# A change to a kernel

A Trainium2 kernel in raw Bass. Each change is traced through the code before it is run; then its result is given, and at the end why.

## The inputs

From the reference program:

~~~python
kernel_name = 'mk_xattn_ffn_d1_seqx_r2_1772a6'
~~~

The reference program's inputs, by name, type and shape:

~~~text
x: float32 [4, 2048, 512]
ctx_1024: float32 [4, 154, 512]
L0_xattn_Wq: float32 [1024, 512]
L0_xattn_Wk: float32 [512, 512]
L0_xattn_Wv: float32 [256, 512]
L0_xattn_Wo: float32 [512, 512]
L0_xattn_lam: float32 []
L0_xattn_g: float32 [512]
L0_ffn_ln1_g: float32 [512]
L0_ffn_ln1_b: float32 [512]
L0_ffn_w1: float32 [2048, 512]
L0_ffn_b1: float32 [2048]
L0_ffn_ln2_g: float32 [2048]
L0_ffn_ln2_b: float32 [2048]
L0_ffn_w2: float32 [512, 2048]
L0_ffn_b2: float32 [512]
~~~

## The kernel

This version passes the check below. Parts that the changes do not touch are left out, as marked.

~~~python
import math
from contextlib import ExitStack
import concourse.bass as bass
from concourse import mybir
F32 = mybir.dt.float32
F16 = mybir.dt.float16
ALU = mybir.AluOpType
ACT = mybir.ActivationFunctionType
AX = mybir.AxisListType
P = 128
D = 512
KD = D // P
BATCH, T, S = 4, 2048, 154
H, KV, DH = 16, 8, 32
HID = 2048
JH = HID // P
TB = 512
TT = TB // P
NBLK = BATCH * T // TB
BLK_PER_BATCH = T // TB
UNITS = 2 * H
KUNITS = 2 * KV
QM = UNITS * DH // P
UPT = P // DH
SR = S - P
SPAD = P + DH
STK = 3 * DH
STKM = STK + 3
MSCALE = 64.0
WSCALE = 256.0
LOG_PSCALE = math.log(1024.0)
VSCALE = 16.0
VC = DH + 1
EPS = 1e-5
LAMBDA_INIT = 0.8 - 0.6 * math.exp(-0.3 * 12)
UPB = 3
TBLK = -(-UNITS // UPB)
NT = TT * TBLK
# ... lines 39 to 45 stand in the diff
LN1_ROWS_AT = {2: (0,), 3: (1,), 4: (2,), 5: (3,)}
X_HI_AT = {6: (0,), 7: (1,), 8: (2,), 9: (3,)}
X_LO_AT = {7: (0,), 8: (1,), 9: (2,), 10: (3,)}
def tokens(text):
    return [(w[0], int(w[1:])) for w in text.split()]
PE_PROLOGUE = tokens("x0 q0 q1 q2 a0 q3 m0 q4 m1 q5 t0 t1 m2 q6 t2 m3 q7 t3 m4 t4 t5 m5 t6 t7 m6 t8 t9 m7 t10 t11 m8 t12 t13 "
                     "m9 t14 t15 m10 n0")
DVE_PROLOGUE = tokens("x0 a0 t0 t1 t2 t3 m0 t4 t5 m1 t6 t7 m2 t8 m3 t9 t10 m4 t11 m5 t12 t13 m6 t14 t15 m7 m8 m9 m10 n0 n1")
ACT_PROLOGUE = tokens("x0 q0 q1 a0 q2 s0 q3 q4 q5 t0 t1 q6 t2 q7 t3 t4 t5 t6 t7 t8 t9 t10 t11 t12 t13 t14 t15")
POOL_PROLOGUE = tokens("q0 q1 p0 q2 q3 p1 q4 q5 p2 q6 q7 p3")
FIRST = tokens("r1 w0 s0 b0 w1 s1 x1 w2 v0 w3 s2 q0 w4 v1 w5 s3 w6 v2 w7 s4 q1 t0 w8 v3 w9 s5 q2 w10 v4 s6 t1 w11 v5 s7 q3 w12 v6 t2 "
               "w13 v7 w14 w15")
ROUNDED_AHEAD, SIGNS_AHEAD = 3, 2
ROUNDER = 1.5 * 2.0 ** 23
# ... lines 60 to 72 left out
def maxima_beside(j):
    first = sum(MAXIMA_AT[:j])
    return list(range(first, first + MAXIMA_AT[j]))
def wait(eng, sem, c, per, k):
    if isinstance(c, int) and c * per + k <= 0:
        return
    eng.wait_ge(sem, c * per + k)
# ... lines 80 to 84 left out
def build(nc, x, ctx, wq, wk, wv, wo, lam, g, ln1_g, ln1_b, w1, b1, ln2_g, ln2_b, w2, b2, out):
    x_blk = x.rearrange("b t d -> (b t) d").rearrange("(c s p) d -> c p s d", s=TT, p=P)
    out_blk = out.rearrange("b t d -> (b t) d").rearrange("(c s p) d -> c p s d", s=TT, p=P)
    k_store = nc.dram_tensor("k_store", (STKM, KUNITS, BATCH, SPAD), F16, kind="Internal").ap()
    v_store = nc.dram_tensor("v_store", (BATCH, P, 2 * (KV * DH + QM // 2 * P)), F16, kind="Internal").ap()
    VM = KV * DH
    with ExitStack() as es:
        def sb(name, shape, dt):
            return es.enter_context(nc.sbuf_tensor(name, shape, dt))
        def sem(name):
            return es.enter_context(nc.semaphore(name))
        ps = es.enter_context(nc.psum_tensor("ps", [P, 8, 512], F32))
        B_SREST, B_Q, B_O, B_L = 4, 5, 6, 7
# ... lines 98 to 110 left out
        wqT_hi, wqT_lo = sb("wqT_hi", [P, KD, 2 * H * DH], F16), sb("wqT_lo", [P, KD, 2 * H * DH], F16)
        woT_hi, woT_lo = sb("woT_hi", [P, KD, D], F16), sb("woT_lo", [P, KD, D], F16)
        w1T, w2T = sb("w1T", [P, KD, HID], F16), sb("w2T", [P, JH, D], F16)
        ident, ident16 = sb("ident", [P, P], F32), sb("ident16", [P, P], F16)
# ... lines 115 to 117 left out
        neglam = sb("neglam", [P, 1], F32)
        vec_src = [(b1, JH), (ln2_g, JH), (ln2_b, JH), (g, KD), (ln1_g, KD), (ln1_b, KD)]
        NV = sum(n for _, n in vec_src)
        vec_cols = sb("vec_cols", [P, NV], F32)
        vec_at = [sum(n for _, n in vec_src[:i]) for i in range(len(vec_src))]
# ... lines 123 to 127 left out
        b1ln16 = sb("b1ln16", [P, KD, 2], F16)
        g2_row, out_const = sb("g2_row", [P, D], F32), sb("out_const", [P, D], F32)
        k_att = sb("k_att", [P, KUNITS, SPAD], F16)
        MR = QM // 2 * UPT
        v_att = sb("v_att", [P, KV * (VC + DH) + MR * (VC + DH)], F16)
# ... lines 133 to 136 left out
        stack_raw = sb("stack_raw", [P, UNITS * TB // 2], F32)
        stack = stack_raw[:].bitcast(F16).rearrange("p (u t) -> p u t", u=UNITS)
# ... lines 139 to 145 left out
        ARENA = 2 * 5 * TB + 3 * TT * D + JH * TB - TT * D
# ... lines 147 to 152 left out
        probs_raw = part(2 * 5 * TB)
        probs = probs_raw.rearrange("p (b n t) -> p b n t", b=2, n=5)
        x_in = probs_raw[:, 0:TT * D].rearrange("p (s d) -> p s d", s=TT)
        negmax = probs_raw[:, 6 * TB:6 * TB + TT * UNITS].rearrange("p (t u) -> p t u", t=TT)
        negmax16 = probs_raw[:, 6 * TB + TT * UNITS:6 * TB + TT * (UNITS + P // 2)].bitcast(F16).rearrange(
            "p (t e u) -> p t e u", t=TT, u=UNITS)
        def x_split(tt):
            at = 4 * TB + tt * D if tt < 2 else 8 * TB + (tt - 2) * D
            return probs_raw[:, at:at + D].bitcast(F16).rearrange("p (e d) -> p e d", e=2)
        xrows16 = part(KD * TB).bitcast(F16).rearrange("p (e k t) -> p e k t", e=2, k=KD)
        x_res_raw = part(TT * D)
        x_res = x_res_raw.rearrange("p (s d) -> p s d", s=TT)
        gg_raw = part(JH * TB)
        gg16 = gg_raw.bitcast(F16).rearrange("p (j e t) -> p j e t", j=JH, e=2)
        q32 = sb("q32", [P, 2, TB], F32)
        p16 = sb("p16", [P, 2, 5, TB], F16)
        p16_raw = p16[:].rearrange("p a b t -> p (a b t)").bitcast(F32)
# ... lines 170 to 181 stand in the diff
        cut16 += TT * KD * 6
        l_inv = attn_raw[:, cut16:cut16 + 2 * TT * UPT].rearrange("p (e b u) -> p e b u", e=2, b=2)
        cut16 += 2 * TT * UPT
        attn_mv = attn_raw[:, cut16:cut16 + 2 * TT].rearrange("p (t s) -> p t s", t=TT)
        attn_meansq = attn_raw[:, cut16 + 2 * TT:cut16 + 3 * TT]
        xhat = attn_raw[:, 0:TT * D].rearrange("p (s d) -> p s d", s=TT)
        gelu_t = attn_raw[:, 0:NG * TB].rearrange("p (b t) -> p b t", b=NG)
        gsq_t = attn_raw[:, NG * TB:2 * NG * TB].rearrange("p (b t) -> p b t", b=NG)
        acc = attn_raw[:, 2 * NG * TB:(2 * NG + 2) * TB].rearrange("p (e t) -> p e t", e=2)
        row_words = sb("row_words", [P, TB // 2], F32)
        negmaxT = row_words[0:2 * UNITS, 0:TB // 2].bitcast(F16)
        signs = attn_raw[:, 0:8 * TB].bitcast(F16).rearrange("p (n t) -> p n t", n=16)
        sign_first = g2_row[:].bitcast(F16).rearrange("p (n t) -> p n t", n=2)
        k16 = attn_raw[:, 0:KV * BATCH * SPAD // 2].bitcast(F16).rearrange(
            "p (m e b s) -> p m e b s", m=KUNITS // UPT, e=2, b=BATCH)
        vec_rows = row_words[0:NV, 0:P]
        v_new = [attn_raw[:, at:at + 3 * TB // 2] for at in (6 * TB, 15 * TB // 2, 0, 3 * TB // 2)]
        v_first, v_second = attn_raw[:, 6 * TB:], attn_raw[:, 0:3 * TB]
        bias_sums = attn_raw[:, 8 * TB:8 * TB + 4 * JH].rearrange("p (e j) -> p e j", e=2)
        krows, kshift = k_att[0:2], k_att[0:3]
        stack_ones = p16[0:UNITS, 1, 4, :]
        ln2_16 = sb("ln2_16", [P, 2, 2, JH], F16)
# ... lines 204 to 213 left out
        s_ident0, s_ident, s_consts = sem("ident_zero"), sem("ident_ready"), sem("consts_ready")
        s_vec, s_vect, s_vecc = sem("vectors_loaded"), sem("vectors_transposed"), sem("vectors_copied")
        s_w = [sem(f"ffn_weights_loaded{n}") for n in range(W_PIECES)]
        s_stage = [sem(f"stage_loaded{n}") for n in range(NSTG)]
        s_tile, s_tile_hi, s_tile_out = sem("tile_transposed"), sem("tile_hi"), sem("tile_out")
        s_gcol = sem("g_scaled")
        s_kv, s_k_hi, s_k_lo = sem("kv_product"), sem("k_hi"), sem("k_lo")
        s_kst, s_vst = sem("k_stored"), [sem(f"v_stored{b}") for b in range(BATCH)]
        s_krst, s_vhi, s_vnew = sem("key_rows_stored"), sem("v_scaled_and_hi"), sem("v_new")
        s_vones, s_sones, s_sone_row = sem("v_ones"), sem("stack_ones"), sem("stack_ones_stored")
        s_krows, s_v0 = sem("key_rows"), sem("v_cleared")
        s_aabs = sem("abs_summed_by_scalar")
        s_abs, s_abssum, s_scale = sem("abs_summed"), sem("abs_total"), sem("scale_step")
        s_round, s_sign, s_ternT, s_ternC = (sem(n) for n in (
            "weights_rounded", "sign_ready", "ternary_transposed", "ternary_copied"))
        s_w2 = sem("w2_transposed")
        s_b1ln, s_l2, s_pick, s_lnrow, s_lncopy, s_spread, s_bias, s_rows = (sem(n) for n in (
            "b1ln_split", "ln2_split", "pick_ready", "ln2_product", "ln2_copied", "ln2_spread", "bias_ready", "rows_ready"))
        s_xin, s_xres, s_katt, s_vatt = (sem(n) for n in (
            "x_in_loaded", "x_res_loaded", "k_att_loaded", "v_att_loaded"))
        s_st1, s_ag1, s_var1, s_rstd1, s_xhat1 = (sem(n) for n in (
            "ln1_stats", "ln1_aggr", "ln1_var", "ln1_rstd", "ln1_rows"))
        s_off1 = sem("ln1_offsets")
        s_xt, s_xt_hi, s_xt_lo = sem("x_transposed"), sem("x_hi"), sem("x_lo")
        s_xr_hi, s_xr32, s_xr_lo, s_xd = sem("x_rows_hi"), sem("x_rows_f32"), sem("x_rows_lo"), sem("x_rows_transposed")
        s_q, s_q_hi, s_q_lo = sem("q_product"), sem("q_hi"), sem("q_lo")
        s_pair_seen = sem("q_pair_seen")
        s_qst = [sem("even_pair_stacked"), sem("odd_pair_stacked")]
        s_qst0 = [sem("even_pair_stacked_by_pool"), sem("odd_pair_stacked_by_pool")]
        s_t, s_tmax, s_nmhi, s_nmlo, s_nmt, s_nmc, s_nmst = (sem(n) for n in (
            "row_scores", "row_max", "negmax_hi", "negmax_lo", "negmax_transposed", "negmax_copied", "negmax_stacked"))
        s_s, s_p, s_p_hi, s_r_hi, s_lo_dve, s_lo_pool, s_pv, s_inv, s_norm, s_att = (sem(n) for n in (
# ... lines 246 to 252 stand in the diff
            "out_projected", "mid_ready", "ln2_stats", "ln2_aggr", "ln2_var", "ln2_rstd", "ln2_rows"))
        s_ht, s_ht_hi, s_ht_lo = sem("h_transposed"), sem("h_hi"), sem("h_lo")
        s_f1, s_gelu, s_gsq, s_gg_hi, s_gg_lo, s_acc = (sem(n) for n in (
            "hidden", "gelu", "gelu_square", "gelu_hi", "gelu_lo", "gelu_summed"))
        s_f2, s_sums, s_gln, s_rstd4, s_const = (sem(n) for n in (
            "ffn_out", "gelu_sums", "gelu_ln_step", "gelu_rstd", "const_added"))
        s_stored = [sem(f"out_stored{tt}") for tt in range(TT)]
        s_gstep, s_gscaled = sem("gelu_ln_small_step"), sem("gelu_ln_scaled")
        tiles = [(ctx[b, r:r + n, :], n, "ctx", (b, r)) for b in range(BATCH) for r, n in ((0, P), (P, SR))]
        tiles += [(wk[r * P:(r + 1) * P, :], P, "wk", r) for r in range(D // P)]
        tiles += [(wv[r * P:(r + 1) * P, :], P, "wv", r) for r in range(VM // P)]
        tiles += [(wo[r * P:(r + 1) * P, :], P, "wo", r) for r in range(KD)]
        tiles += [(wq[r * P:(r + 1) * P, :], P, "wq", r) for r in range(QM)]
        N_KV_TILES = 2 * BATCH + D // P + VM // P
# ... lines 267 to 276 left out
        def wait_stacked(engine, c, odd, pairs):
            if c:
                engine.wait_ge(s_qst[odd], QDMA + QDMA * QM // 4 * (c - 1) + QDMA * pairs)
            if c == 0 and pairs:
                engine.wait_ge(s_qst[odd], QDMA // 2 * pairs)
            if c < 2 and c + pairs:
                engine.wait_ge(s_qst0[odd], QDMA if c else QDMA // 2 * pairs)
        def values_beside(n):
            return [b for b in range(BATCH) if T_VALUES + b == n]
        def rest_values(b, i):
            rows = slice(DH * i, DH * i + SR)
            part = ps[rows, 6 + b % 2, VM:2 * VM].rearrange("p (m e d) -> p m e d", e=2, d=DH)[:, :, i // 2, :]
            hi, lo = (v_new[b][rows, VM:].bitcast(F16).rearrange(
                "p (h m e d) -> p h m e d", h=2, e=UPT, d=DH)[:, h, :, i, :] for h in range(2))
            return part, hi, lo
        def main_values(b):
            hi, lo = (v_new[b][:, 0:VM].bitcast(F16)[:, h * VM:(h + 1) * VM] for h in range(2))
# ... lines 294 to 322 left out
        def sign_tile(n):
            if n < JH:
                return signs[:, (n + 8) % 16]
            return natural(n - 2)[0].bitcast(F16)[:, 0:D] if n >= JH + 2 else sign_first[:, n - JH]
        block = es.enter_context(nc.Block())
        @block.sync
        def _(sp):
            def setup():
                for n, (src, rows, _, _) in enumerate(tiles):
# ... lines 332 to 334 left out
                    if n == VEC_AT:
                        for at, (src, n_rows) in zip(vec_at, vec_src):
                            sp.dma_start(vec_rows[at:at + n_rows, :], src.rearrange("(k p) -> k p", p=P)).then_inc(s_vec, 16)
                        sp.dma_start(neglam[:], lam.rearrange("(a b) -> a b", a=1).broadcast_to([P, 1])).then_inc(s_vec, 16)
# ... lines 339 to 354 left out
                sp.dma_start(k_att[0:STKM], k_store[:, :, b, :]).then_inc(s_katt, 16)
            def load_values(b):
                if b:
                    wait(sp, s_pv, b * BLK_PER_BATCH, QM, 0)
                hi, lo, rest_hi, rest_lo = (v_store[b][:, n0:n1] for n0, n1 in (
                    (0, VM), (VM, 2 * VM), (2 * VM, 2 * VM + MR * DH), (2 * VM + MR * DH, 2 * VM + 2 * MR * DH)))
                sp.dma_start(v_main[:, :, 0:DH], hi.rearrange("p (h d) -> p h d", d=DH)).then_inc(s_vatt, 16)
                sp.dma_start(v_main_lo, lo.rearrange("p (h d) -> p h d", d=DH)).then_inc(s_vatt, 16)
                sp.dma_start(v_rest.rearrange("p m i c -> p (m i) c")[:, :, 0:DH],
                             rest_hi.rearrange("p (h d) -> p h d", d=DH)).then_inc(s_vatt, 16)
                sp.dma_start(v_rest_lo.rearrange("p m i d -> p (m i d)"), rest_lo).then_inc(s_vatt, 16)
            def load_x_in(c):
                if c <= 2:
                    wait(sp, s_xt, c, TT, 0)
                else:
                    wait(sp, s_xr_lo, c - 2, TT, 0)
                if c >= 2:
                    wait(sp, s_pv, c - 1, QM, 0)
                sp.dma_start(x_in if c >= 2 else x_in0, x_blk[c]).then_inc(s_xin, 16)
            def transpose_ternary(n):
                sp.wait_ge(s_sign, n + 1)
                sp.dma_start_transpose(ternary_out(n)[0], sign_tile(n)).then_inc(s_w2, 16)
            def load_x_res(c, tt):
                if c:
                    wait(sp, s_stored[tt], c, 16, 0)
                sp.dma_start(x_res[:, tt, :], x_blk[c][:, tt, :]).then_inc(s_xres, 16)
            def stack_queries(c, p, before):
                wait(sp, s_q_lo, c, QM, 2 * p + 2)
                if before is not None:
                    sp.sem_inc(s_pair_seen, 1)
                    wait(sp, s_s, before, 2 * QM, 4 * p + 4)
                for i in range(UPT if c else UPT // 2):
                    slots = stack[:, PAIR * p:PAIR * (p + 1), :].rearrange("p (n i) t -> p n i t", n=2)
                    for c3, e in enumerate((0, 1, 0)):
                        sp.dma_start(slots[DH * c3:DH * c3 + DH, :, i, :],
                                     q_pair[p % 2][DH * i:DH * i + DH, :, e, :]).then_inc(s_qst[p % 2], 16)
            def transpose_rows(c):
                wait(sp, s_q, c - 1, QM, QM)
                for tt in range(TT):
# ... lines 394 to 399 stand in the diff
                    sp.dma_start(stack[STK + e:STK + e + 1, :, :],
                                 negmaxT[UNITS * e:UNITS * (e + 1), :]).then_inc(s_nmst, 16)
            def store(c, tt):
                wait(sp, s_out, c, TT, tt + 1)
                sp.dma_start(out_blk[c][:, tt, :], x_res[:, tt, :]).then_inc(s_stored[tt], 16)
            def iteration(i):
                if i:
                    store(i - 1, 0)
                    for tt in range(1, TT):
                        store(i - 1, tt)
                        load_x_res(i, tt - 1)
                    load_x_res(i, TT - 1)
                if i == 0:
# ... lines 413 to 418 stand in the diff
                if i + 2 < NBLK:
                    load_x_in(i + 2)
# ... lines 421 to 434 stand in the diff
                if p == 1:
                    sp.wait_ge(s_sones, 1)
                    sp.dma_start(stack[STKM - 1:STKM, :, :], stack_ones).then_inc(s_sone_row, 16)
                if p == 0:
                    load_x_in(1)
            sp.wait_ge(s_sign, JH - 2)
            for tt in range(TT):
                load_x_res(0, tt)
            stack_maxima(0)
            for i in range(NBLK):
                iteration(i)
            for tt in range(TT):
                store(NBLK - 1, tt)
            for tt in range(TT):
                sp.wait_ge(s_stored[tt], NBLK * 16)
        @block.gpsimd
        def _(pool):
# ... lines 452 to 457 left out
            def setup():
                pool.memset(ident[:], 0.0).then_inc(s_ident0, 1)
                pool.wait_ge(s_ident0, 1)
                pool.affine_select(out=ident[:], in_=ident[:], compare_op=ALU.not_equal, fill=1.0, base=0,
# ... lines 462 to 469 left out
            def stack_queries(p):
                wait(pool, s_q_lo, 0, QM, 2 * p + 2)
                slots = stack[:, PAIR * p:PAIR * (p + 1), :].rearrange("p (n i) t -> p n i t", n=2)
                for i in range(UPT // 2, UPT):
                    for c3, e in enumerate((0, 1, 0)):
                        pool.dma_start(slots[DH * c3:DH * c3 + DH, :, i, :],
                                       q_pair[p % 2][DH * i:DH * i + DH, :, e, :]).then_inc(s_qst0[p % 2], 16)
            def store_values(b):
                pool.wait_ge(s_vnew, 5 * b + 5)
                pool.dma_start(v_store[b], v_new[b].bitcast(F16)).then_inc(s_vst[b], 16)
# ... lines 480 to 482 left out
            def power_half(c, n):
                cols = slice(n * TT // 2, (n + 1) * TT // 2)
                wait(pool, s_var3, c, 2, n + 1)
                pool.tensor_tensor(rstd[:, 2, cols], var[:, 2, cols], neghalf[:, cols], ALU.pow).then_inc(s_rstd3, 1)
# ... lines 487 to 491 left out
            def probs_lo(c, gi):
                wait(pool, s_p_hi, c, 2 * QM, 2 * gi + 1)
                split = p_split[gi % 2]
                pool.tensor_tensor(split[:, 1, 0:2, :], probs[:, gi % 2, 0:2, :], split[:, 0, 0:2, :],
                                   ALU.subtract).then_inc(s_lo_pool, 1)
# ... lines 497 to 502 left out
            def sum_gelu(c, j):
                wait(pool, s_gsq, c, JH, j + 1)
                if j == 1:
                    wait(pool, s_sums, c, 1, 0)
                    wait(pool, s_pv, c, QM, QM)
# ... lines 508 to 514 left out
            def iteration(i):
                ahead, ahead2 = i < NBLK - 1, i < NBLK - 2
# ... lines 517 to 528 left out
                if ahead:
                    q_lo(i + 1, QATT)
# ... lines 531 to 534 left out
                if ahead:
                    for n in range(QATT + 1, QM):
# ... lines 537 to 544 left out
            for what, n in POOL_PROLOGUE:
                if what == "q":
                    q_lo(0, n)
                elif what == "p":
                    stack_queries(n)
            for i in range(NBLK):
                iteration(i)
            add_constant(NBLK - 1, range(TT))
            power(3, s_gln, s_rstd4, NBLK - 1)
        @block.scalar
        def _(act):
            def setup():
                act.wait_ge(s_consts, 1)
                for n, (_, rows, kind, at) in enumerate(tiles):
                    act.wait_ge(s_tile, n + 1)
                    bank = ps[:, n % 4, :].rearrange("p (k r) -> p k r", k=KD)
                    if kind == "ctx":
                        b, r = at
                        act.copy(ctxT[:, :, b, r:r + rows], bank[:, :, 0:rows]).then_inc(s_tile_hi, 1)
                    elif kind in ("wk", "wv"):
                        dst = wkT if kind == "wk" else wvT
                        act.copy(dst[:, :, at * P:(at + 1) * P], bank).then_inc(s_tile_hi, 1)
                    elif kind == "wq":
                        act.mul(wqT_hi[:, :, at * P:(at + 1) * P], bank, WSCALE).then_inc(s_tile_hi, 1)
                    else:
                        act.wait_ge(s_gcol, 1)
                        for k in range(KD):
                            ins = act.activation(woT_hi[:, k, at * P:(at + 1) * P], bank[:, k, :], ACT.Identity,
                                                 scale=g_col[:, k:k + 1])
                        ins.then_inc(s_tile_hi, 1)
                    for g in keys_beside(n):
# ... lines 576 to 580 left out
                        act.copy(k16[:, m, 0, 2 * pair:2 * pair + 2, 0:S], src).then_inc(s_k_hi, 1)
# ... lines 582 to 591 left out
            def weight_sum(n):
# ... lines 593 to 596 left out
                done = sum(at < n for at in SUMS_BY_ACT)
# ... lines 598 to 600 left out
                if n not in range(len(tiles)):
                    act.wait_ge(s_kst, 16 * 3 * KUNITS // UPT)
                    abs_out = attn_raw[:, 4 * TB:6 * TB].bitcast(F16)
                act.activation(abs_out, src, ACT.Abs, accum_out=wabs[:, w, col:col + 1]).then_inc(s_aabs, 1)
            def x_hi(c, tts=range(TT)):
                for tt in tts:
                    wait(act, s_xt, c, TT, tt + 1)
                    act.copy(xrows16[:, 0, :, tt * P:(tt + 1) * P],
                             ps[:, x_bank(c, tt), :].rearrange("p (k t) -> p k t", k=KD)).then_inc(s_xt_hi, 1)
            def q_hi(c, n):
# ... lines 611 to 617 left out
                wait(act, s_q32, c, QM, n + 1)
                act.copy(q_pair[p % 2][:, n % 2, 0, :], q32[:, n % 2, :]).then_inc(s_q_hi, 1)
            def exponentials(c, gi):
                buf, split = gi % 2, p_split[gi % 2]
                wait(act, s_s, c, 2 * QM, 2 * gi + 1)
                if gi == 0 and 0 < c < NBLK - 1:
                    wait_rows(act, s_xt, s_xd, c + 1)
                if gi >= 2:
                    wait(act, s_pv, c, QM, gi - 1)
                act.activation(probs[:, buf, 0:2, :], ps[:, 0:2, :], ACT.Exp).then_inc(s_p, 1)
                wait(act, s_s, c, 2 * QM, 2 * gi + 2)
                act.activation(probs[:, buf, 2:5, :], ps[:, 2:5, :], ACT.Exp).then_inc(s_p, 1)
                for half in range(2):
                    wait(act, s_p, c, 2 * QM, 2 * gi + half + 1)
# ... lines 632 to 641 stand in the diff
                    act.activation(rows16[:, 0, k, :], ps[:, B_H + k, :], ACT.Identity,
                                   scale=g1_col[:, k:k + 1]).then_inc(s_ht_hi, 1)
            def gelu(c, j):
                wait(act, s_f1, c, JH, j + 1)
                if j == 0:
                    wait(act, s_f2, c, TT, 0)
                if j >= NG:
                    wait(act, s_acc, c, JH - 1, max(1, j - NG))
                    wait(act, s_gg_lo, c, JH, j - NG + 1)
                act.activation(gelu_t[:, j % NG, :], ps[:, B_H + j % 2, :], ACT.Gelu, bias=bias1[:, j:j + 1],
                               scale=wstep[:, 0:1]).then_inc(s_gelu, 1)
                wait(act, s_gelu, c, JH, j + 1)
                act.activation(gg16[:, j, 0, :], gelu_t[:, j % NG, :], ACT.Identity,
                               scale=g2_col[:, j:j + 1]).then_inc(s_gg_hi, 1)
# ... lines 656 to 669 left out
            def ternary_copy(n):
# ... lines 671 to 674 left out
                act.copy(dst, src).then_inc(s_ternC, 1)
# ... lines 676 to 680 left out
            def x_rows_hi(c, tts):
                for tt in tts:
                    wait(act, s_xr32, c - 2, TT, tt + 1)
                    act.copy(x_split(tt)[:, 0, :], x_in[:, tt, :]).then_inc(s_xr_hi, 1)
            def load_table(function):
                act.activation(table[:, 1:2], table[:, 0:1], function)
            def iteration(i):
                ahead, ahead2 = i < NBLK - 1, i < NBLK - 2
                for what, n in ATTEND if i else FIRST:
                    if what == "s":
                        exponentials(i, n)
                    elif what == "t":
                        attn_hi(i, n)
# ... lines 694 to 699 left out
                attn_hi(i, KD - 1)
                load_table(ACT.Gelu)
                if ahead:
                    for n in range(QATT, QEARLY):
# ... lines 704 to 728 left out
            for i in range(NBLK):
                iteration(i)
        @block.vector
        def _(dve):
            def vector_columns():
# ... lines 734 to 738 left out
                dve.tensor_scalar(neglam[:], neglam[:], -1.0, None, ALU.mult).then_inc(s_gcol, 1)
            def setup():
# ... lines 741 to 759 left out
                dve.tensor_copy(ident16[:], ident[:]).then_inc(s_consts, 1)
                for n, (_, rows, kind, at) in enumerate(tiles):
# ... lines 762 to 764 left out
                    if kind == "wq":
                        dve.wait_ge(s_tile_hi, n + 1)
                        cols = slice(at * P, (at + 1) * P)
                        dve.scalar_tensor_tensor(wqT_lo[:, :, cols], bank, WSCALE, wqT_hi[:, :, cols],
                                                 ALU.mult, ALU.subtract).then_inc(s_tile_out, 1)
                    elif kind == "wo":
                        dve.wait_ge(s_tile_hi, n + 1)
                        cols = slice(at * P, (at + 1) * P)
                        for k in range(KD):
                            ins = dve.scalar_tensor_tensor(woT_lo[:, k, cols], bank[:, k, :], g_col[:, k:k + 1],
                                                           woT_hi[:, k, cols], ALU.mult, ALU.subtract)
# ... lines 776 to 875 left out
            def x_lo(c, tts=range(TT)):
                for tt in tts:
                    wait(dve, s_xt_hi, c, TT, tt + 1)
                    cols = slice(tt * P, (tt + 1) * P)
                    dve.tensor_tensor(xrows16[:, 1, :, cols], ps[:, x_bank(c, tt), :].rearrange("p (k t) -> p k t", k=KD),
                                      xrows16[:, 0, :, cols], ALU.subtract).then_inc(s_xt_lo, 1)
# ... lines 882 to 901 left out
            def copy_maxima(c):
                wait(dve, s_nmt, c, 1, 1)
                wait(dve, s_nmst, c, 32, 0)
                dve.tensor_copy(negmaxT, ps[0:2 * UNITS, B_O, 0:TB // 2].bitcast(F16)).then_inc(s_nmc, 1)
            def probs_lo(c, gi):
                buf, split = gi % 2, p_split[gi % 2]
                wait(dve, s_p, c, 2 * QM, 2 * gi + 2)
                dve.tensor_copy(split[:, 0, 4, :], probs[:, buf, 4, :]).then_inc(s_r_hi, 1)
                wait(dve, s_p_hi, c, 2 * QM, 2 * gi + 2)
                wait(dve, s_r_hi, c, QM, gi + 1)
                dve.tensor_tensor(split[:, 1, 2:5, :], probs[:, buf, 2:5, :], split[:, 0, 2:5, :],
                                  ALU.subtract).then_inc(s_lo_dve, 1)
            def normalise(c, gi):
                mp, odd = divmod(gi, 2)
                sums = ps[:, B_O:B_L + 1, 0:2 * UPT * VC].rearrange("p b (u c) -> p b u c", c=VC)
                wait(dve, s_pv, c, QM, gi + 1)
# ... lines 918 to 930 stand in the diff
                        ins = dve.bn_stats(attn_stats[:, tt, mp, :], attn[:, tt, :])
# ... lines 932 to 938 stand in the diff
                dve.memset(gate[:], 0.0)
                for tt in range(TT):
                    ins = dve.bn_aggr(attn_mv[:, tt, :], attn_stats[:, tt, :, :].rearrange("p m s -> p (m s)"))
                ins.then_inc(s_aag, 1)
                wait(dve, s_aag, c, 1, 1)
                dve.tensor_tensor(attn_meansq, attn_mv[:, :, 0], attn_mv[:, :, 0], ALU.mult).then_inc(s_amq, 1)
                wait(dve, s_amq, c, 1, 1)
# ... lines 946 to 953 stand in the diff
                dve.tensor_scalar(rms_scale[:], rstd[:, 1, :], (1.0 - LAMBDA_INIT) / WSCALE, None,
                                  ALU.mult).then_inc(s_rsc, 1)
                wait(dve, s_rsc, c, 1, 1)
                wait(dve, s_xres, c, 16 * TT, 16 * TT)
                def mid(half):
                    for tt in (2 * half, 2 * half + 1):
                        wait(dve, s_wo, c, TT, tt + 1)
                        dve.scalar_tensor_tensor(x_res[:, tt, :], ps[:, tt, :], rms_scale[:, tt:tt + 1],
                                                 x_res[:, tt, :], ALU.mult, ALU.add).then_inc(s_mid, 1)
                def variances(half):
                    tts = slice(2 * half, 2 * half + 2)
                    for tt in (2 * half, 2 * half + 1):
                        wait(dve, s_mid, c, TT, tt + 1)
                        dve.bn_stats(stats[:, 1, tt, :], x_res[:, tt, :]).then_inc(s_st2, 1)
# ... lines 968 to 983 left out
            def h_lo(c):
                for k in range(KD):
                    wait(dve, s_ht_hi, c, KD, k + 1)
                    dve.scalar_tensor_tensor(rows16[:, 1, k, :], ps[:, B_H + k, :], g1_col[:, k:k + 1],
                                             rows16[:, 0, k, :], ALU.mult, ALU.subtract).then_inc(s_ht_lo, 1)
# ... lines 989 to 1021 left out
            def iteration(i):
                ahead, ahead2 = i < NBLK - 1, i < NBLK - 2
# ... lines 1024 to 1026 left out
                for what, n in ATTEND if i else FIRST:
# ... lines 1028 to 1031 left out
                    elif what == "t":
                        attn_lo(i, n)
# ... lines 1034 to 1084 left out
            for i in range(NBLK):
                iteration(i)
            gelu_norm(NBLK - 1)
            for tt in range(TT):
                add_ffn(NBLK - 1, tt, tt)
                add_shift(NBLK - 1, tt)
        @block.tensor
        def _(pe):
            def setup():
                pe.wait_ge(s_ident, 2)
                for n, (_, rows, kind, at) in enumerate(tiles):
                    pe.wait_ge(s_stage[n % NSTG], 16 * (n // NSTG + 1))
                    if n >= 4:
                        pe.wait_ge(s_tile_hi, n - 3)
                        lo_read = sum(t[2] in ("wq", "wo") for t in tiles[:n - 3])
                        if lo_read:
                            pe.wait_ge(s_tile_out, lo_read)
                    for k in range(KD):
                        ins = pe.transpose(ps[:, n % 4, k * P:k * P + rows], stage[0:rows, n % NSTG, k * P:(k + 1) * P],
                                           ident[0:rows, 0:rows])
                    ins.then_inc(s_tile, 1)
                    if n == N_KV_TILES - 1:
                        pe.wait_ge(s_vec, 16 * NVEC)
                        pe.transpose(ps[:, 7, 0:NV], vec_rows, ident[0:NV, 0:NV]).then_inc(s_vect, 1)
# ... lines 1109 to 1135 left out
                pe.wait_ge(s_tile_out, sum(t[2] in ("wq", "wo") for t in tiles))
# ... lines 1137 to 1142 left out
            def ternary(n):
# ... lines 1144 to 1149 left out
                for k in range(KD):
                    cols = slice(k * P, (k + 1) * P)
                    ins = pe.matmul(ps[:, bank, cols], tile[:, cols], ident16[:], start=True, stop=True)
# ... lines 1153 to 1176 left out
            def split_product(dst, w_hi, w_lo, r_hi, r_lo, first, last):
                pe.matmul(dst, w_hi, r_hi, start=first, stop=False)
                pe.matmul(dst, w_hi, r_lo, start=False, stop=False)
                return pe.matmul(dst, w_lo, r_hi, start=False, stop=last)
            def x_transposes(c, tts=range(TT)):
                for tt in tts:
# ... lines 1183 to 1185 left out
                    for k in range(KD):
                        ins = pe.transpose(ps[:, x_bank(c, tt), k * P:(k + 1) * P], rows[:, k * P:(k + 1) * P], ident[:])
                    ins.then_inc(s_xt, 1)
            def queries(c, n):
# ... lines 1190 to 1207 left out
                for k in range(KD):
                    cols = slice(m * P, (m + 1) * P)
                    ins = split_product(ps[:, query_bank(c, n), :], wqT_hi[:, k, cols], wqT_lo[:, k, cols], xrows16[:, 0, k, :],
# ... lines 1211 to 1228 left out
            def transpose_maxima(c):
                wait(pe, s_nmlo, c, 1, 1)
                for tt in range(TT):
                    ins = pe.transpose(ps[:, B_O, 0:TB // 2].bitcast(F16)[:, tt * P:(tt + 1) * P],
                                       negmax16[:, tt, :, :].rearrange("p e u -> p (e u)"), ident16[:])
                ins.then_inc(s_nmt, 1)
            def scores(c, gi):
                if gi == 0:
                    wait(pe, s_nmst, c, 32, 32)
                    if c == 0:
                        pe.wait_ge(s_ternC, JH)
                        pe.wait_ge(s_sone_row, 16)
                    if c:
                        wait(pe, s_gln, c - 1, 1, 1)
                        wait(pe, s_y, c - 1, TT, 2)
                    if 0 < c < NBLK - 1:
# ... lines 1245 to 1251 stand in the diff
                    if i == 1:
                        ins.then_inc(s_s, 1)
                for i in range(UPT):
                    u = UPT * gi + i
                    ins = pe.matmul(ps[DH * i:DH * i + DH, B_SREST, :], k_att[0:STKM, key_unit(u), P:SPAD],
                                    stack[0:STKM, u, :], start=True, stop=True)
                ins.then_inc(s_s, 1)
            def values(c, gi):
                mp, split = ORDER[gi] % (QM // 2), p_split[gi % 2]
                wait(pe, s_lo_dve, c, QM, gi + 1)
                wait(pe, s_lo_pool, c, QM, gi + 1)
                wait(pe, s_norm, c, QM, gi)
                if gi == 0:
                    pe.wait_ge(s_vatt, 64 * (c // BLK_PER_BATCH + 1))
                    if c == 0:
                        wait(pe, s_xt_lo, 1, TT, TT)
                    elif c < NBLK - 1:
                        wait(pe, s_q32, c + 1, QM, 1)
                for tt in range(TT):
                    cols = slice(tt * P, (tt + 1) * P)
                    o = ps[:, B_O + tt // 2, tt % 2 * UPT * VC:(tt % 2 + 1) * UPT * VC].rearrange("p (i c) -> p i c", c=VC)
                    pe.matmul(o, split[:, 0, 4, cols], v_rest[:, mp, :, :], start=(tt % 2 == 0), stop=False)
                    pe.matmul(o, split[:, 1, 4, cols], v_rest[:, mp, :, :], start=False, stop=False)
                    pe.matmul(o[:, :, 0:DH], split[:, 0, 4, cols], v_rest_lo[:, mp, :, :], start=False, stop=False)
                    for i in range(UPT):
                        kv = (UPT * mp + i) // (H // KV)
                        pe.matmul(o[:, i, :], split[:, 0, i, cols], v_main[:, kv, :], start=False, stop=False)
                        pe.matmul(o[:, i, :], split[:, 1, i, cols], v_main[:, kv, :], start=False, stop=False)
# ... lines 1280 to 1297 stand in the diff
            def h_transposes(c):
                if c == 0:
                    pe.wait_ge(s_w2, 16 * JH)
                if c < NBLK - 1:
                    wait(pe, s_q32, c + 1, QM, 5)
                else:
                    wait(pe, s_y, c - 1, TT, TT)
                for tt in range(TT):
                    wait(pe, s_xhat2, c, TT, tt + 1)
                    for k in range(KD):
                        ins = pe.transpose(ps[:, B_H + k, tt * P:(tt + 1) * P], xhat[:, tt, k * P:(k + 1) * P], ident[:])
                ins.then_inc(s_ht, 1)
            def hidden(c, j):
                if j >= 2:
                    wait(pe, s_gelu, c, JH, j - 1)
                for k in range(KD):
                    if j == 0:
                        wait(pe, s_ht_lo, c, KD, k + 1 if k else 2)
                    for e in range(2):
                        ins = pe.matmul(ps[:, B_H + j % 2, :], w1T[:, k, j * P:(j + 1) * P], rows16[:, e, k, :],
# ... lines 1318 to 1341 left out
                for e in range(2):
                    for tt in range(TT):
                        ins = pe.matmul(ps[:, B_H, e * TT + tt:e * TT + tt + 1], acc[:, e, tt * P:(tt + 1) * P],
                                        ones[:, 0:1], start=True, stop=True)
                ins.then_inc(s_sums, 1)
            def iteration(i):
                ahead, ahead2 = i < NBLK - 1, i < NBLK - 2
                for what, n in ATTEND if i else FIRST:
                    if what == "s":
                        scores(i, n)
                    elif what == "b":
                        bias_vector()
                    elif what == "x":
                        pe.wait_ge(s_bias, 2)
# ... lines 1356 to 1363 stand in the diff
                    elif what == "f" and i:
                        ffn_late(i - 1, n, range(JH // 4, JH))
                    elif what == "h" and i:
                        ffn_late(i - 1, n, range(JH // 2))
                    elif what == "i" and i:
                        ffn_late(i - 1, n, range(JH // 2, JH))
                    elif what == "g" and i:
                        gelu_sums(i - 1)
# ... lines 1372 to 1379 stand in the diff
                if ahead:
                    for n in range(QATT, QEARLY):
                        queries(i + 1, n)
                h_transposes(i)
                if ahead:
                    for n in range(QEARLY, QM):
                        queries(i + 1, n)
                banks = (2, 3) if ahead else range(TT)
                for j in range(JH):
                    beside = maxima_beside(j) if ahead else []
                    hidden(i, j)
                    if i == 0:
                        output_vectors(j)
                    for tb in beside[:2]:
# ... lines 1394 to 1417 left out
            for i in range(NBLK):
                iteration(i)
            gelu_sums(NBLK - 1)
# ... lines 1421 to 1439 left out
~~~

## The check

Each version is built for the chip and then run in the instruction-level simulator with its race detector on. The run must end, and the outputs must be finite and agree with the reference within bounds. A version can fail by a data race, a semaphore race, a deadlock, NaN or inf, wrong values, a read of memory that it has not written, or a refusal by the build. The simulator fills memory that was never written with NaN and refuses most reads of bytes that still belong to an earlier tile.

## Change 1, to the kernel above

~~~diff
--- before.py
+++ after.py
@@ -39,7 +39,6 @@
 ORDER = [m for p in range(QM // 2) for m in (p, p + QM // 2)]
 ATTEND = [(w[0], int(w[1:] or 0)) for w in (
     "e2 g f2 y0 y1 y2 s0 q0 z0 z1 z2 s1 h3 v0 s2 i3 v1 y3 z3 s3 q1 v2 s4 q2 t0 v3 s5 q3 v4 s6 t1 v5 s7 v6 t2 v7").split()]
-SCORES_BEFORE = {0: 5, 1: 7, 2: QM, 3: QM}
 QATT, QEARLY = 4, 7
 FLAG = 3
 NG = 3
@@ -170,12 +169,13 @@
         ln2_rows, pick = p16_raw[0:4, 2 * P:2 * P + D], p16_raw[0:4, 0:2 * P].rearrange("p (e n) -> p e n", e=2)
         rows16 = sb("rows16", [P, 2, KD, TB], F16)
         x_in0 = rows16[:].rearrange("p e k t -> p (e k t)").bitcast(F32).rearrange("p (s d) -> p s d", s=TT)
-        attn16 = rows16
+        attn16 = rows16[:].rearrange("p e k t -> p (e k t)").rearrange("p (k e t) -> p k e t", k=KD, e=2)
         q16 = sb("q16", [P, 2, 2, 2, TB], F16)
         q_pair = [q16[:, 0], q16[:, 1]]
         attn_raw = sb("attn_raw", [P, 9 * TB], F32)
         o_norm = [attn_raw[:, n * TB:(n + 1) * TB] for n in range(2)]
-        attn = attn_raw[:, 2 * TB:3 * TB].rearrange("p (t d) -> p t d", t=TT)
+        attn = o_norm[1].rearrange("p (t d) -> p t d", t=TT)
+        attn_nat = attn_raw[:, 2 * TB:3 * TB].bitcast(F16).rearrange("p (e t) -> p e t", e=2)
         p_split = [p16[:], attn_raw[:, 3 * TB:8 * TB].bitcast(F16).rearrange("p (e n t) -> p e n t", e=2, n=5)]
         cut16 = 8 * TB + 4 * JH
         attn_stats = attn_raw[:, cut16:cut16 + TT * KD * 6].rearrange("p (t m s) -> p t m s", t=TT, m=KD)
@@ -246,7 +246,7 @@
             "scores", "probs", "probs_hi", "rest_probs_hi", "probs_lo_by_dve", "probs_lo_by_pool", "values_done", "inverse_sum",
             "values_normed", "attn_ready"))
         s_q32, s_y, s_out = sem("q_copied"), sem("ffn_out_read"), sem("out_ready")
-        s_attT, s_att_hi, s_att_lo = sem("attn_transposed"), sem("attn_hi"), sem("attn_lo")
+        s_attT, s_att_hi, s_att_lo = sem("attn_transposed_by_dma"), sem("attn_hi"), sem("attn_lo")
         s_ast, s_aag, s_amq = sem("attn_stats"), sem("attn_aggr"), sem("attn_mean_square")
         s_var2, s_rstd2, s_rsc = sem("rms_var"), sem("rms_rstd"), sem("rms_scaled")
         s_wo, s_mid, s_st2, s_ag2, s_var3, s_rstd3, s_xhat2 = (sem(n) for n in (
@@ -394,6 +394,12 @@
                     wait(sp, s_xr_lo, c - 2, TT, tt + 1)
                     sp.dma_start_transpose(xrows16[:, :, :, tt * P:(tt + 1) * P].rearrange("p e k t -> p (e k) t"),
                                            x_split(tt).rearrange("p e d -> p (e d)")).then_inc(s_xd, 16)
+            def transpose_attn(c, mp):
+                wait(sp, s_att_lo, c, KD, mp + 1)
+                if c == 0 and mp == 0:
+                    sp.wait_ge(s_xt, 2 * TT)
+                sp.dma_start_transpose(attn16[:, mp, :, :].rearrange("p e (a t) -> p (e a) t", a=TT),
+                                       attn_nat.rearrange("p e t -> p (e t)")).then_inc(s_attT, 16)
             def stack_maxima(c):
                 wait(sp, s_nmc, c, 1, 1)
                 for e in range(2):
@@ -413,6 +419,7 @@
                     for p, (n0, n1) in enumerate(((0, 9), (9, 12))):
                         for n in range(n0, n1):
                             transpose_ternary(JH + n)
+                        transpose_attn(0, p)
                         stack_queries(1, p, 0)
                 if i + 1 < NBLK and (i + 1) % BLK_PER_BATCH == 0:
                     load_keys((i + 1) // BLK_PER_BATCH)
@@ -421,14 +428,26 @@
                 if i == 0:
                     for n in range(12, JH):
                         transpose_ternary(JH + n)
+                        if n == 12:
+                            transpose_attn(0, KD - 2)
+                    transpose_attn(0, KD - 1)
                 if i + 1 < NBLK and (i + 1) % BLK_PER_BATCH == 0:
                     load_values((i + 1) // BLK_PER_BATCH)
                 if i + 1 < NBLK:
-                    for p in range(0 if i else QATT // 2, QM // 2):
-                        stack_queries(i + 1, p, i)
+                    for p in range(QM // 2):
+                        if i and p < QATT // 2:
+                            transpose_attn(i, p)
+                        if i and p == QATT // 2:
+                            transpose_attn(i, KD - 2)
+                            transpose_attn(i, KD - 1)
+                        if i or p >= QATT // 2:
+                            stack_queries(i + 1, p, i)
                     if i + 2 < NBLK:
                         transpose_rows(i + 2)
                     stack_maxima(i + 1)
+                else:
+                    for mp in range(KD):
+                        transpose_attn(i, mp)
             setup()
             for p in range(QM // 2):
                 stack_queries(0, p, None)
@@ -632,10 +651,9 @@
                     act.copy(split[:, 0, 2 * half:2 * half + 2, :],
                              probs[:, buf, 2 * half:2 * half + 2, :]).then_inc(s_p_hi, 1)
             def attn_hi(c, mp):
-                wait(act, s_attT, c, KD, mp + 1)
-                if c == 0 and mp == 0:
-                    act.wait_ge(s_xt, 2 * TT)
-                act.copy(attn16[:, 0, mp, :], ps[:, B_SREST, :]).then_inc(s_att_hi, 1)
+                wait(act, s_att, c, KD, mp + 1)
+                wait(act, s_attT, c, 16 * KD, 16 * mp)
+                act.copy(attn_nat[:, 0, :], attn.rearrange("p t d -> p (t d)")).then_inc(s_att_hi, 1)
             def h_hi(c):
                 wait(act, s_ht, c, 1, 1)
                 for k in range(KD):
@@ -918,13 +936,14 @@
                 dve.reciprocal(l_inv[:, odd, :, :], sums[:, :, :, DH]).then_inc(s_inv, 1)
                 wait(dve, s_inv, c, QM, gi + 1)
                 wait(dve, s_att, c, KD, mp)
+                if odd:
+                    wait(dve, s_att_hi, c, KD, mp)
                 dve.tensor_tensor(o_norm[odd].rearrange("p (b u d) -> p b u d", b=2, d=DH), sums[:, :, :, 0:DH],
                                   l_inv[:, odd, :, :].unsqueeze(3).broadcast_to([P, 2, 2 * UPT, DH]),
                                   ALU.mult).then_inc(s_norm, 1)
                 if odd:
                     wait(dve, s_norm, c, QM, gi + 1)
-                    wait(dve, s_attT, c, KD, mp)
-                    dve.scalar_tensor_tensor(attn.rearrange("p t d -> p (t d)"), o_norm[1], neglam[:, 0:1], o_norm[0],
+                    dve.scalar_tensor_tensor(o_norm[1], o_norm[1], neglam[:, 0:1], o_norm[0],
                                              ALU.mult, ALU.add).then_inc(s_att, 1)
                     wait(dve, s_att, c, KD, mp + 1)
                     for tt in range(TT):
@@ -932,7 +951,7 @@
                     ins.then_inc(s_ast, 1)
             def attn_lo(c, mp):
                 wait(dve, s_att_hi, c, KD, mp + 1)
-                dve.tensor_tensor(attn16[:, 1, mp, :], ps[:, B_SREST, :], attn16[:, 0, mp, :],
+                dve.tensor_tensor(attn_nat[:, 1, :], attn.rearrange("p t d -> p (t d)"), attn_nat[:, 0, :],
                                   ALU.subtract).then_inc(s_att_lo, 1)
             def rms_variance(c):
                 wait(dve, s_ast, c, KD, KD)
@@ -946,8 +965,8 @@
                 dve.scalar_tensor_tensor(var[:, 1, :], attn_meansq, EPS * VSCALE * VSCALE, attn_mv[:, :, 1], ALU.add,
                                          ALU.add).then_inc(s_var2, 1)
             def mid_rows(c, ahead2):
+                attn_lo(c, KD - 1)
                 rms_variance(c)
-                attn_lo(c, KD - 1)
                 if ahead2:
                     ln1_stats(c + 2, (0, 1))
                 wait(dve, s_rstd2, c, 1, 1)
@@ -1245,7 +1264,6 @@
                         wait_rows(pe, s_xt_lo, s_xd, c + 1)
                 else:
                     wait(pe, s_p, c, 2 * QM, 2 * gi)
-                    wait(pe, s_att_lo, c, KD, sum(n <= gi for n in SCORES_BEFORE.values()))
                 for i in range(UPT):
                     u = UPT * gi + i
                     ins = pe.matmul(ps[:, i, :], k_att[0:STKM, key_unit(u), 0:P], stack[0:STKM, u, :], start=True, stop=True)
@@ -1280,18 +1298,11 @@
                         ins = pe.matmul(o[:, i, 0:DH], split[:, 0, i, cols], v_main_lo[:, kv, :], start=False,
                                         stop=(tt % 2 == 1 and i == UPT - 1))
                 ins.then_inc(s_pv, 1)
-            def transpose_attn(c, mp):
-                wait(pe, s_att, c, KD, mp + 1)
-                wait(pe, s_p, c, 2 * QM, 2 * SCORES_BEFORE[mp])
-                wait(pe, s_att_lo, c, KD, mp)
-                for tt in range(TT):
-                    ins = pe.transpose(ps[:, B_SREST, tt * P:(tt + 1) * P], attn[:, tt, :], ident[:])
-                ins.then_inc(s_attT, 1)
             def out_projection(c, tt, pairs):
-                wait(pe, s_att_lo, c, KD, pairs[-1] + 1)
+                wait(pe, s_attT, c, 16 * KD, 16 * (pairs[-1] + 1))
                 cols = slice(tt * P, (tt + 1) * P)
                 for k in pairs:
-                    ins = split_product(ps[:, tt, :], attn16[:, 0, k, cols], attn16[:, 1, k, cols], woT_hi[:, k, :],
+                    ins = split_product(ps[:, tt, :], attn16[:, k, 0, cols], attn16[:, k, 1, cols], woT_hi[:, k, :],
                                         woT_lo[:, k, :], k == 0, k == KD - 1)
                 if pairs[-1] == KD - 1:
                     ins.then_inc(s_wo, 1)
@@ -1356,8 +1367,6 @@
                         x_transposes(n)
                     elif what == "v":
                         values(i, n)
-                    elif what == "t":
-                        transpose_attn(i, n)
                     elif what == "e" and i:
                         ffn_late(i - 1, n, range(JH // 4))
                         transpose_maxima(i)
@@ -1372,8 +1381,6 @@
                     elif what == "q" and ahead:
                         queries(i + 1, n)
                 for tt in range(TT):
-                    if tt == 2:
-                        transpose_attn(i, KD - 1)
                     out_projection(i, tt, (0, 1, 2))
                 for tt in range(TT):
                     out_projection(i, tt, (3,))
~~~

### Trace

1. The diff in order.
- `SCORES_BEFORE` is removed.
- `attn16` becomes a `[P, KD, 2, TB]` view of `rows16`. `attn` becomes `o_norm[1]`. `attn_nat` is F16 `[P, 2, TB]` at `attn_raw[2*TB:3*TB]`.
- `s_attT` is renamed and now counts 16 per DMA.
- The sync queue gains `transpose_attn(c, mp)`, which waits on `s_att_lo` and, for the first one, on `s_xt`.
- `iteration` on the sync queue places these transposes: block 0 in the two `p` passes, among ternaries 28 to 31 and after them; later blocks inside the `stack_queries` loop; the last block in an `else`.
- `attn_hi` reads `attn`, writes `attn_nat[:, 0]`, and waits on `s_att` and `s_attT`.
- `normalise` gains a wait on `s_att_hi`, loses one on `s_attT`, and combines in place.
- `attn_lo` writes `attn_nat[:, 1]`. `mid_rows` calls it before `rms_variance`.
- TensorE's `scores` loses the `s_att_lo` wait, TensorE's `transpose_attn` and its calls go, and `out_projection` waits on `s_attT`.

2. Layout of the DMA transpose. The input per partition is 2 × 512 = 1024 F16, eight blocks of 128 columns indexed (e, tt). The output view `"p e (a t) -> p (e a) t"` is `[128, 8, 128]`. Block (e, tt) lands transposed at `attn16[d, mp, e, tt*128 + token]`, and `out_projection` reads `attn16[:, k, e, cols]`, the same place. It is two-byte, SBUF to SBUF, and issued from the sync queue, as the Trainium skill's DMA page requires. The arithmetic agrees.

3. Can `attn_nat` be overwritten while a DMA still reads it? `attn_hi(c, mp)` waits for `s_attT` at 64c + 16mp, the full count of the previous transpose. Transpose mp+1 is issued only after `s_att_lo` of mp+1, which follows that `attn_hi`. So only one of these transposes is in flight at a time, and the 16-count is never filled by a mixture. That wait settles it.

4. Is `o_norm[1]` safe as `attn`? Its next writer is `normalise` for the next odd group, which waits on `s_att_hi` at mp. VectorE's own readers, `attn_lo(mp-1)` and the `bn_stats`, precede the `reciprocal` whose `s_inv` is waited on before the write. In both lists `t0` stands before `v3`, `t1` before `v5` and `t2` before `v7`, so the reader is ahead in the queue. The in-place combine uses identical input and output patterns. Nothing is lost here.

5. Is `rows16` free for the DMA? In block 0 `x_in0` lies there, and `sp.wait_ge(s_xt, 2 * TT)` covers TensorE's reads of it. Later, `hidden(c-1, …)` reads `rows16`; the transpose follows `s_att_lo`, `s_att_hi`, `s_att`, `s_norm`, `s_pv`, and the values matmuls come after `hidden` on TensorE, whose matmuls complete in program order. `h_hi` waits on `s_ht`, downstream of the projection.

6. The sync queue is in order, and every transpose now sits behind its earlier waits. Block 0 comes first. `transpose_attn(0, 0)` stands behind ternaries 16 to 24, and `transpose_attn(0, 1)` behind `stack_queries(1, 0, 0)` and ternaries 25 to 27. `stack_queries(1, 0, 0)` needs `s_s` at 4 and two low halves of queries; `q0` and `q1` precede `t0`. `attn_hi(0, 1)` at `t1` needs 16, and `attn_hi(0, 2)` at `t2` needs 32. `w10` precedes `t1` and `w12` precedes `t2`, so the needed signs appear earlier in FIRST; their exact production is in left-out lines.

7. Still block 0: `load_x_in(2)` follows on the queue. It waits for `s_xt` at 8 and `s_pv` at (2−1)·8 = 8, every values group of block 0. Can `s_pv` reach 8 with only two transposes issued? `values(0, 7)` needs `s_norm` at 7. Groups up to 6 need `normalise(0, 5)`, which waits on `s_att_hi` at 2, so `s_attT` at 16: available. The `normalise(0, 7)` after it needs `s_att_hi` at 3, so `s_attT` at 32: also available. `transpose_attn(0, 2)` after `load_x_in(2)` then supplies the 48 that `attn_hi(0, 3)` needs after the loop. Block 0 drains on the printed lines.

8. Block 1, the same question. The sync queue in `iteration(1)` does the stores of block 0, the `x_res` loads, no keys (2 % 4 is not 0), then `load_x_in(3)`, and only afterwards the loop whose first call is `transpose_attn(1, 0)`. `load_x_in(3)` runs `wait(sp, s_pv, c - 1, QM, 0)` with c = 3. QM is 32·32/128 = 8, so it waits for `s_pv` ≥ 16. `values` increments `s_pv` once per group, so 16 means all eight groups of block 1 are done.

9. What do groups 0 to 7 of block 1 need? ATTEND ends `q2 t0 v3 s5 q3 v4 s6 t1 v5 s7 v6 t2 v7`. ScalarE at `t0` runs `attn_hi(1, 0)`: `s_attT` ≥ 64, satisfied by block 0's four transposes. `normalise(1, 3)` waits on `s_att_hi` at 4 + 1 = 5 and goes on. ScalarE at `t1` runs `attn_hi(1, 1)`: `wait(act, s_attT, c, 16 * KD, 16 * mp)` is 64 + 16 = 80. The only instruction that brings `s_attT` to 80 is `transpose_attn(1, 0)`.

10. The ring closes. `transpose_attn(1, 0)` is behind `load_x_in(3)` on the sync queue, which needs `s_pv` at 16. ScalarE is held at `t1`, before `s7`, so the exponentials of group 7 never issue and `values(1, 7)` cannot start. VectorE is held as well: `attn_lo(1, 1)` at `t1` waits for `s_att_hi` at 6, so `normalise(1, 5)` never sets `s_norm` for `values(1, 6)`. `s_pv` stops at about 14 of 16. No other queue issues `transpose_attn`, so nothing can break the ring. Step 7 escaped only because block 0 issues two transposes before its `load_x_in(2)`.

11. Remaining places. `out_projection` waits at 64c + 48 and 64c + 64, matching 16 per transpose. The removed `s_att_lo` wait in `scores` guarded `B_SREST` against the old transposes; after `s0` that bank is now used only by the scores in the attention loop, and `s_p` guards the exponential's read. Moving `attn_lo` ahead of `rms_variance` leaves its `s_att_hi` wait intact.

12. Weighing. The layout, the buffer reuse and the counts hold, and block 0 runs through. In block 1 the sync queue waits for all values groups before issuing the transpose that ScalarE needs to finish them. This is met on every schedule, before any block 1 output exists. The forecast is a deadlock.

Verdict before the run: it deadlocks (chance of passing: 3 in 100).

### Result

The version deadlocked.

~~~text
DeadlockException: Deadlock detected!
simulate(): machine quiescent with 48 timeline(s) still parked — deadlock:
  core 0 I-16496: parked on SemWait { wait: SyncWait { sync_type: semaphore, id: 197, ant_name: Some("values_normed"), wait_mode: sem_ge_imm, wait_value: Some(14), wait_reg: None }, receive_overhead_ns: 29 }
  core 0 I
~~~

## Trying a fix

Step 10 names it: `values_normed` at 14 is `values(1, 6)`, 8 + 6, parked behind that ring; the remaining lines are cut. `load_values` at block 3 repeats the slip through `s_pv`. Transposes 0 and 1 must precede both loads.

~~~diff
--- before.py
+++ after.py
@@ -422,4 +422,7 @@
                         transpose_attn(0, p)
                         stack_queries(1, p, 0)
+                if 0 < i < NBLK - 1:
+                    for mp in range(QATT // 2):
+                        transpose_attn(i, mp)
                 if i + 1 < NBLK and (i + 1) % BLK_PER_BATCH == 0:
                     load_keys((i + 1) // BLK_PER_BATCH)
@@ -436,6 +439,4 @@
                 if i + 1 < NBLK:
                     for p in range(QM // 2):
-                        if i and p < QATT // 2:
-                            transpose_attn(i, p)
                         if i and p == QATT // 2:
                             transpose_attn(i, KD - 2)
~~~

`attn_hi(i, 1)` and `attn_hi(i, 2)` get their 16 and 32 before any wait for the block's full `s_pv`; `attn_hi(i, 3)` needs 48 only after the loop. Order and counts of the transposes stay, and the query stacking keeps its place after the loads. The main risk is a race or ring in later blocks, through left-out lines, that the deadlock hid; a pass is likelier. Chance of passing: 77 in 100.

The patched version passed the check.

The pass confirms that issuing transposes 0 and 1 ahead of both loads breaks the ring, and that no second fault stood behind it in the simulator; the patched version was not run on a chip. It cures the fault and keeps the whole change. The try's "must" asks more than the printed waits show: `values(i, 7)` needs `normalise(i, 6)`, which goes back through `normalise(i, 5)` to `attn_hi(i, 1)` and so to transpose 0 alone. Whether transpose 1 too has to precede the loads rests on VectorE's order in left-out lines. `load_keys` in blocks 3, 7 and 11 now stands behind transpose 1, and up to block 13 transposes 2 and 3 still follow `load_x_in(i + 2)`, so there they cannot overlap the block's values groups.

## Why change 1 failed

The deciding rule is the code's own wait arithmetic on one in-order queue: work that a wait needs may not stand behind that wait. Before the change the same `s_pv` wait was harmless, because TensorE made the transposes in its own stream, between the groups. A chip would hang too: the Trainium skill's page on debugging hangs names unsatisfiable semaphore waits.

The trace in hindsight. The forecast was right, and by the real cause; steps 8 to 10 decided it. Step 10's last sentence says "only because" of two transposes; the printed waits require one. Steps 3 and 4 leave out `xhat`, which takes the bytes of `attn_nat` and `o_norm[1]` after a block's last pair; its writer is in left-out lines. Step 6 leaned on left-out lines for the signs; the stop at a block 1 count shows that all of block 0's values groups got through. The patched version keeps the transpose layout, the reuse of `attn_nat` and the in-place combine, so its pass supports steps 2 to 5 in the simulator only.

To carry over. When work moves to another in-order queue, list every wait already ahead of it there, and check whether any of them needs progress that depends on the moved work, in a middle trip as well as the first.
